# A change to a kernel

A Trainium2 kernel in Tile for eight cores. Each change is traced through the code before it is run; then its result is given, and at the end why.

## The inputs

From the reference program:

~~~python
kernel_name = 'mk_vit_tower_d1_tok_img768_r4_6ebbcb'
~~~

The reference program's inputs, by name, type and shape, before any split over the cores:

~~~text
x: bfloat16 [32, 3, 96, 96]
L0_tok_W: bfloat16 [192, 768]
L0_tok_b: bfloat16 [192]
L0_attn_w_norm1: bfloat16 [192]
L0_attn_W_in: bfloat16 [384, 192]
L0_attn_W_gate: bfloat16 [384, 192]
L0_attn_W_xproj: bfloat16 [128, 384]
L0_attn_W_dt: bfloat16 [384, 96]
L0_attn_b_dt: bfloat16 [384]
L0_attn_A_log: bfloat16 [384, 16]
L0_attn_D_skip: bfloat16 [384]
L0_attn_W_out: bfloat16 [192, 384]
L0_attn_w_ffn_norm: bfloat16 [192]
L0_attn_W_up: bfloat16 [512, 192]
L0_attn_W_gate_ffn: bfloat16 [512, 192]
L0_attn_W_down: bfloat16 [192, 512]
L0_ffn_scale: bfloat16 [192]
L0_ffn_gate_w: bfloat16 [16, 192]
L0_ffn_gate_b: bfloat16 [16]
L0_ffn_w1: bfloat16 [16, 192, 384]
L0_ffn_b1: bfloat16 [16, 384]
L0_ffn_w2: bfloat16 [16, 192, 192]
L0_ffn_b2: bfloat16 [16, 192]
~~~

## The kernel

This version passes the check below.

~~~python
from contextlib import ExitStack
import math
from concourse import mybir
import concourse.bass as bass
from concourse.masks import make_identity
from concourse.libnrt import PhysicalAddress, get_dma_mask_from_physical, logical_to_physical_core_id
BF = mybir.dt.bfloat16
F32 = mybir.dt.float32
A = mybir.AluOpType
F = mybir.ActivationFunctionType
E = mybir.EngineType
NT = 144
SPLIT = ((0, 3), (3, 3), (6, 3), (9, 3), (12, 2), (14, 2))
NDG = 9
ONE2 = 1.0019375085830688
ALPHA = 1.702
CL = 7.0 * ALPHA
SMAX = CL / (1.0 + math.exp(-CL))
LNEXP = "natural_log_exp_and_others"
KK = (96, 98)
def input_shard_spec():
    return {"x": (("core_a", "core_b", "hbm"), None, None, None)}
def kernel(tc, ins, outs):
    nc = tc.nc
    ins = {k: v[tuple(slice(None) for _ in v.shape)] for k, v in ins.items()}
    outs = [v[tuple(slice(None) for _ in v.shape)] for v in outs]
    act = nc.scalar.activation
    vec = nc.vector
    gp = nc.gpsimd
    mm = nc.tensor.matmul
    tr = nc.tensor.transpose
    with ExitStack() as st:
        cp = st.enter_context(tc.sbuf_pool(name="const", bufs=1))
        pp = st.enter_context(tc.psum_pool(name="ps", bufs=1))
        st.enter_context(tc.manual_schedule(engines={E.Activation, E.PE, E.DVE, E.Pool}))
        def S(shape, dt, name):
            return cp.tile(shape, dt, name=name)
        nbk = [0]
        def bank(dt=F32, tag="bk"):
            bufs = 3 if tag == "bk" else 1
            nbk[0] += 1
            return pp.tile([128, 512 if dt == F32 else 1024], dt, name=f"{tag}{nbk[0]}", tag=tag, bufs=bufs)
        x_sb = S([72, 1536], BF, "x_sb")
        xsrc = ins["x"].rearrange("b c (hp py) w -> (b c hp) (py w)", py=16)
        wt_sb = S([128, 2, 768], BF, "wt_sb")
        nc.sync.dma_start(out=wt_sb[0:96], in_=ins["L0_tok_W"].rearrange("(j p) d -> p j d", p=96))
        nc.scalar.dma_start(out=x_sb[:, 0:768], in_=xsrc[:, 0:768])
        nc.sync.dma_start(out=x_sb[:, 768:1536], in_=xsrc[:, 768:1536])
        alog = S([128, 3, 16], BF, "alog")
        nc.sync.dma_start(out=alog[:], in_=ins["L0_attn_A_log"].rearrange("(p j) s -> p j s", j=3))
        wdt = S([128, 3, 96], BF, "wdt")
        nc.scalar.dma_start(out=wdt[:], in_=ins["L0_attn_W_dt"].rearrange("(p j) d -> p j d", j=3))
        wx = S([128, 384], BF, "wx")
        nc.scalar.dma_start(out=wx[:], in_=ins["L0_attn_W_xproj"])
        junk = S([128, 256], BF, "junk")
        xp = S([128, 2, 6, 128], BF, "xp")
        brow = S([128, 192], BF, "brow")
        browc = S([128, 192], BF, "browc")
        bmc = S([128, 1], BF, "bmc")
        nwmb = S([128, 6], BF, "nwmb")
        bdt = S([128, 384], BF, "bdt")
        ident = S([128, 128], BF, "ident")
        vec.memset(junk[:].bitcast(F32), 0.0)
        make_identity(nc, ident[:])
        gp.memset(wt_sb[96:128].bitcast(F32), 0.0)
        vec.memset(xp[64:128].bitcast(F32), 0.0)
        ones = S([128, NT], BF, "ones")
        vec.memset(ones[:], 1.0)
        vec.memset(bdt[:].bitcast(F32), 0.0)
        vec.memset(browc[:].bitcast(F32), 0.0)
        vec.memset(bmc[:], 0.0)
        nc.sync.dma_start(out=brow[0:1, :], in_=ins["L0_tok_b"].unsqueeze(0))
        wga = S([128, 3, 192], BF, "wga")
        nc.sync.dma_start(out=wga[:], in_=ins["L0_attn_W_gate"].rearrange("(p j) d -> p j d", j=3))
        win = S([128, 3, 192], BF, "win")
        nc.sync.dma_start(out=win[:], in_=ins["L0_attn_W_in"].rearrange("(p j) d -> p j d", j=3))
        wn1 = S([96, 2], BF, "wn1")
        nc.sync.dma_start(out=wn1[:], in_=ins["L0_attn_w_norm1"].rearrange("(j p) -> p j", p=96))
        nc.sync.dma_start(out=bdt[0:1, :], in_=ins["L0_attn_b_dt"].unsqueeze(0))
        dsk = S([128, 3], BF, "dsk")
        nc.sync.dma_start(out=dsk[:], in_=ins["L0_attn_D_skip"].rearrange("(p j) -> p j", j=3))
        wout = S([96, 2, 384], BF, "wout")
        nc.sync.dma_start(out=wout[:], in_=ins["L0_attn_W_out"].rearrange("(j p) d -> p j d", p=96))
        wgf = S([128, 4, 192], BF, "wgf")
        nc.sync.dma_start(out=wgf[:], in_=ins["L0_attn_W_gate_ffn"].rearrange("(p j) d -> p j d", j=4))
        wup = S([128, 4, 192], BF, "wup")
        nc.sync.dma_start(out=wup[:], in_=ins["L0_attn_W_up"].rearrange("(p j) d -> p j d", j=4))
        wdn = S([96, 2, 512], BF, "wdn")
        nc.sync.dma_start(out=wdn[:], in_=ins["L0_attn_W_down"].rearrange("(j p) d -> p j d", p=96))
        wfn = S([96, 2], BF, "wfn")
        nc.sync.dma_start(out=wfn[:], in_=ins["L0_attn_w_ffn_norm"].rearrange("(j p) -> p j", p=96))
        scl = S([96, 2], BF, "scl")
        nc.sync.dma_start(out=scl[:], in_=ins["L0_ffn_scale"].rearrange("(j p) -> p j", p=96))
        gw = S([16, 192], BF, "gw")
        nc.sync.dma_start(out=gw[:], in_=ins["L0_ffn_gate_w"])
        b2 = S([128, 256], BF, "b2")
        fold = S([128, 64], BF, "fold")
        cst = S([128, 4], F32, "cst")
        for i, v in enumerate((1e-11, 1e-5, 1e-6, 1e-10)):
            vec.memset(cst[:, i:i + 1], v)
        eps_n1, eps_ln, eps_f, eps_t = (cst[:, i:i + 1] for i in range(4))
        bc = S([128, NT], BF, "bc")
        id32 = S([96, 96], F32, "id32")
        vec.memset(bc[:].bitcast(F32), 0.0)
        wT = S([128, NT], BF, "wT")
        wra = S([128, 2, 128], BF, "wra")
        gp.memset(wra[:].bitcast(F32), 0.0)
        repl = S([128, 16, 8], BF, "repl")
        gwT = S([98, 2, 16], BF, "gwT")
        tT = S([98, 2, NT], BF, "tT")
        w1 = S([98, 2, 2, 3072], BF, "w1")
        w2 = S([128, 24, 192], BF, "w2")
        gp.memset(b2[:].bitcast(F32), 0.0)
        gp.memset(gwT[96:98, :, :], 0.0)
        gp.memset(tT[96:98, 1, :], 1.0)
        vec.memset(w1[96:98, 1, 0, :].bitcast(F32), 0.0)
        gp.memset(w1[96:98, 1, 1, :].bitcast(F32), ONE2)
        nc.sync.dma_start(out=b2[0:16, 0:192], in_=ins["L0_ffn_b2"])
        nc.sync.dma_start(out=gwT[96:97, 1, :], in_=ins["L0_ffn_gate_b"].unsqueeze(0))
        for gl in range(2):
            for kk in range(2):
                nc.sync.dma_start(
                    out=w1[0:96, kk, gl, :].rearrange("p (e f) -> p e f", e=16),
                    in_=ins["L0_ffn_w1"][:, kk * 96:(kk + 1) * 96, gl * 192:(gl + 1) * 192].rearrange("e p f -> p e f"),
                )
            nc.sync.dma_start(out=w1[96:97, 1, gl, :].rearrange("p (e f) -> p e f", e=16), in_=ins["L0_ffn_b1"][:, gl * 192:(gl + 1) * 192].unsqueeze(0))
        nc.sync.dma_start(out=w2[:], in_=ins["L0_ffn_w2"].rearrange("e i h -> (e i) h").rearrange("(p k) h -> p k h", k=24))
        at = {}
        for (s0, n) in SPLIT:
            for j in range(3):
                at[(s0, n, j)] = S([128, 2, n, 72], BF, f"a{s0}_{j}")
                gp.memset(at[(s0, n, j)][:].rearrange("p h s (b l) -> p (h s b) l", l=36)[:, :, 0], 0.0)
        gp.tensor_copy(id32[:], ident[0:96, 0:96])
        gp.tensor_tensor(fold[:], ident[:, 0:64], ident[:, 64:128], A.add)
        gp.tensor_copy(repl[:], ident[:, 0:16].unsqueeze(2).to_broadcast([128, 16, 8]))
        dbank = pp.tile([128, 512], F32, name="dbank", tag="dum", bufs=1)
        nwarm = [0]
        def warm(n, cols=256):
            for _ in range(n):
                mm(dbank[:, 0:cols], junk[:, 0:128], junk[:, 0:cols], start=(nwarm[0] == 0), stop=False, skip_group_check=True)
                nwarm[0] += 1
        yp2 = dbank[:, 256:256 + NT]
        def mean(v, l, r):
            mm(dbank[0:72, 400 + v:401 + v], l, r, start=False, stop=False, skip_group_check=True)
        def flat(t):
            return t.rearrange("p a b -> p (a b)")
        def j2(t):
            return t.rearrange("p (j t) -> p j t", j=2)
        def bc2(t):
            return t.unsqueeze(1).to_broadcast([96, 2, NT])
        def js(j):
            return slice(j * NT, (j + 1) * NT)
        def colsum(src, tag="bx"):
            ps = bank(tag=tag)
            for j in range(2):
                mm(ps[0:96, 0:NT], ones[0:96, 0:96], src[:, js(j)], start=(j == 0), stop=(j == 1))
            return ps
        def lnn(ps, scale, bias, nm):
            l = S([96, NT], F32, nm)
            act(l[:], ps[0:96, 0:NT], F.Ln, scale=scale, bias=bias[0:96, :])
            return l
        def prepT(name, src, nj, pin, ncol, kt, rows, st=None, tag="bk"):
            dst = S([rows, ncol, nj * pin], BF, name)
            pb = bank(BF, tag=tag)
            for k in range(ncol):
                for j in range(nj):
                    o = k * nj * pin + j * pin
                    sv = src[:, j, k * kt:(k + 1) * kt] if st is None else src[:, j, k::st]
                    tr(pb[0:kt, o:o + pin], sv, ident[0:pin, 0:pin])
            return dst, pb
        nc.scalar.preload_act_table_set(LNEXP)
        warm(11)
        xT = S([128, 2, 432], BF, "xT")
        wtT = S([128, 2, 3, 192], BF, "wtT")
        xv = x_sb[:].rearrange("q (y w x) -> q y w x", y=16, w=6)
        nwm = S([128, 6], F32, "nwm")
        Am = S([128, 48], F32, "Am")
        def xperm(hf):
            pv = xp[0:72, hf].rearrange("q w (y x) -> q w y x", x=16)
            sv = xv[:, hf * 8:(hf + 1) * 8].rearrange("q y w x -> q w y x")
            vec.tensor_copy(pv, sv)
        def xtr(hf):
            pb = bank(BF, tag=("bx", "y")[hf])
            for w in range(6):
                tr(pb[:, w * 72:(w + 1) * 72], xp[:, hf, w, :], ident[:, 0:72])
            return pb
        wms = bank(tag="aux")
        wbk = [bank(BF), bank(BF)]
        for hf in range(2):
            for c in range(3):
                for j in range(2):
                    k0 = c * 256 + hf * 128
                    o = hf * 3 + c
                    mm(wms[:, o:o + 1], wt_sb[0:96, j, k0:k0 + 128], ones[0:96, 0:1], start=(j == 0), stop=(j == 1))
        def wtr(hf):
            for c in range(3):
                for j in range(2):
                    o = c * 192 + j * 96
                    k0 = c * 256 + hf * 128
                    tr(wbk[hf][:, o:o + 96], wt_sb[:, j, k0:k0 + 128], ident[:, 0:96])
        xperm(0)
        vec.tensor_scalar(nwm[:], wms[:, 0:6], -1.0 / 192, None, A.mult)
        xperm(1)
        act(Am[:], flat(alog[:]), F.Exp)
        vec.tensor_scalar(Am[:], Am[:], -1.0, None, A.mult)
        wtr(0)
        xpb0 = xtr(0)
        wtr(1)
        for c in range(3):
            act(wtT[:, 0, c, :], wbk[0][:, c * 192:(c + 1) * 192], F.Identity, bias=nwm[:, c:c + 1])
        bsm = S([1, 2], F32, "bsm")
        vec.reduce_sum(bsm[:, 0:1], brow[0:1, :], axis=mybir.AxisListType.X)
        vec.tensor_copy(xT[:, 0, :], xpb0[:, 0:432])
        vec.tensor_tensor(wtT[:, 1], wbk[1][:, 0:576].rearrange("p (c h) -> p c h", c=3), nwm[:, 3:6].unsqueeze(2).to_broadcast([128, 3, 192]), A.add)
        vec.tensor_scalar(bsm[:, 1:2], bsm[:, 0:1], -1.0 / 192, None, A.mult)
        vec.tensor_scalar(browc[0:1, :], brow[0:1, :], bsm[:, 1:2], None, A.add)
        xpb1 = xtr(1)
        act(xT[:, 1, :], xpb1[:, 0:432], F.Copy)
        wgaT, pbg = prepT("wgaT", wga, 3, 128, 2, 96, 96, tag="hc2")
        act(flat(wgaT[:]), pbg[0:96, 0:768], F.Copy)
        act(nwmb[:], nwm[:], F.Copy)
        act(bmc[0:1, :], bsm[:, 1:2], F.Copy)
        hps = bank()
        for hf in range(2):
            xr = xT[:, hf, :].rearrange("p (v c q) -> p c q v", v=2, c=3)
            for c in range(3):
                for j in range(2):
                    mm(hps[0:96, js(j)], wtT[:, hf, c, j * 96:(j + 1) * 96], xr[:, c], start=(hf == 0 and c == 0 and j == 0), stop=False, skip_group_check=True)
        for j in range(2):
            mm(hps[0:96, js(j)], browc[:, j * 96:(j + 1) * 96], ones[:], start=False, stop=True, skip_group_check=True)
        dg = S([128, NDG, 3, 128], BF, "dg")
        ddg = S([128, 3, 128], BF, "ddg")
        DV = ((8, 2), (8, 1), (8, 0), (7, 2))
        def diag(s, j):
            c = j * 16 + s
            if (s, j) in DV:
                vec.tensor_scalar(dg[:, s, j, :], ident[:], Am[:, c:c + 1], None, A.mult)
            else:
                gp.tensor_tensor(dg[:, s, j, :], ident[:], Am[:, c:c + 1].to_broadcast([128, 128]), A.mult)
        diag(*DV[3])
        diag(*DV[2])
        diag(*DV[1])
        diag(*DV[0])
        sq = S([96, 2 * NT], BF, "sq")
        act(sq[:], hps[0:96, 0:288], F.Square)
        wdtT, pbd = prepT("wdtT", wdt, 3, 128, 1, 96, 96, tag="bx")
        wxT = S([128, 3, 32], BF, "wxT")
        pbx = bank(BF, tag="aux")
        for k in range(3):
            tr(pbx[:, k * 128:(k + 1) * 128], wx[:, k::3], ident[:])
        vec.tensor_copy(wdtT[:, 0, :], pbd[0:96, 0:384])
        vec.tensor_copy(wxT[:], pbx[:, 0:384].rearrange("p (k r) -> p k r", k=3)[:, :, 96:128])
        vps = colsum(sq[:], "bk")
        hcw = S([96, 2 * NT], F32, "hcw")
        for j in range(2):
            vec.tensor_scalar(hcw[:, js(j)], hps[0:96, js(j)], wn1[:, j:j + 1], None, A.mult)
        winT, pbi = prepT("winT", win, 3, 128, 2, 96, 96, tag="y")
        vec.tensor_copy(flat(winT[:]), pbi[0:96, 0:768])
        pms = []
        def pmat(k):
            pm = bank(tag=("aux", "bk", "hc2")[k])
            mm(pm[:, 0:384], wx[0:96, k::3], wdtT[:, 0, :], start=True, stop=True)
            pms.append(pm)
        mT = S([128, 3, 384], BF, "mT")
        ln1 = lnn(vps, (1 + 1e-6) / 192, eps_n1, "ln1")
        rn = S([96, NT], F32, "rn")
        act(rn[:], ln1[:], F.Exp, scale=-0.5)
        nc.scalar.preload_act_table(F.Sigmoid)
        for k in range(3):
            pmat(k)
        warm(6)
        hn = S([96, 2 * NT], BF, "hn")
        vec.tensor_tensor(j2(hn[:]), j2(hcw[:]), bc2(rn[:]), A.mult)
        hc = S([96, 2 * NT], F32, "hc")
        vec.tensor_copy(mT[:, 1, :], pms[1][:, 0:384])
        vec.tensor_copy(mT[:, 2, :], pms[2][:, 0:384])
        vsb = S([96, NT], F32, "vsb")
        ru = S([96, NT], F32, "ru")
        gps = bank(tag="bx")
        zps = bank(tag="y")
        for (ps, w) in ((gps, wgaT), (zps, winT)):
            for j in range(3):
                for k in range(2):
                    mm(ps[:, js(j)], w[:, k, j * 128:(j + 1) * 128], hn[:, js(k)], start=(k == 0), stop=(k == 1))
        sg = (S([128, NT], F32, "sg0"), S([128, 288], F32, "sg1"))
        z = S([128, 432], BF, "z")
        jparts = (slice(0, NT), slice(NT, 3 * NT))
        for sl, t in zip(jparts, sg):
            act(t[:], gps[:, sl], F.Sigmoid)
        act(mT[:, 0, :], pms[0][:, 0:384], F.Copy)
        nc.scalar.preload_act_table_set(LNEXP)
        def mkddg(j):
            vec.tensor_scalar(ddg[:, j, :], ident[:], dsk[:, j:j + 1], None, A.mult)
        mkddg(0)
        mkddg(1)
        vec.tensor_tensor(z[:, jparts[0]], zps[:, jparts[0]], sg[0][:], A.mult)
        vec.tensor_tensor(z[:, jparts[1]], zps[:, jparts[1]], sg[1][:], A.mult)
        vec.tensor_copy(vsb[:], vps[0:96, 0:NT])
        vec.tensor_copy(hc[:], hps[0:96, 0:288])
        for s in range(NDG):
            for j in range(3):
                if (s, j) not in DV:
                    diag(s, j)
        warm(4)
        dps0 = bank(tag="bx")
        dps12 = bank(tag="hc2")
        dps = (dps0[:, 0:NT], dps12[:, 0:NT], dps12[:, NT:2 * NT])
        def mdps(k, j):
            mm(dps[j], mT[:, k, j * 128:(j + 1) * 128], z[:, js(k)], start=False, stop=(k == 2), skip_group_check=True)
        for j in range(3):
            mm(dps[j], bdt[:, j::3], ones[:], start=(j < 2), stop=False, skip_group_check=True)
        for j in range(3):
            mdps(0, j)
        for j in range(3):
            mdps(1, j)
            mdps(2, j)
        bbp = bank(tag="y")
        for i in range(3):
            for k in range(3):
                mm(bbp[:, js(i)], wxT[:, k, i:i + 1].to_broadcast([128, 128]), z[:, js(k)], start=(k == 0), stop=(k == 2))
        xps = bank(tag="aux")
        for k in range(3):
            mm(xps[0:32, 0:NT], wxT[:, k, :], z[:, js(k)], start=(k == 0), stop=(k == 2))
        btp = bank()
        for h in range(2):
            for k in range(3):
                mm(btp[0:72, h * 16:(h + 1) * 16], z[:, k * NT + h * 72:k * NT + (h + 1) * 72], wxT[:, k, 0:16], start=(k == 0), stop=(k == 2))
        bt = S([72, 2, 16], F32, "bt")
        Bd = S([72, 2, 16, 72], BF, "Bd")
        def mkbd(s0, n):
            gp.tensor_tensor(
                Bd[:, :, s0:s0 + n, :],
                ident[0:72, 0:72].unsqueeze(1).unsqueeze(1).to_broadcast([72, 2, n, 72]),
                bt[:, :, s0:s0 + n].unsqueeze(3).to_broadcast([72, 2, n, 72]),
                A.mult,
            )
        def mkbda(s):
            for h in range(2):
                act(Bd[:, h, s, :], ident[0:72, 0:72], F.Copy, scale=bt[:, h, s:s + 1])
        dmn = S([128, 432], F32, "dmn")
        del_ = S([128, 432], F32, "del_")
        dt = S([128, 432], BF, "dt")
        dtz = S([128, 432], BF, "dtz")
        Bb = S([128, 2, 3, 72], BF, "Bb")
        Cb = S([128, 2, 16, 72], BF, "Cb")
        vec.tensor_scalar(dmn[:, jparts[0]], dps[0], 30.0, None, A.min)
        vec.tensor_scalar(dmn[:, jparts[1]], dps12[:, 0:288], 30.0, None, A.min)
        def bcast(lo, k):
            pb = bank()
            for i in range(k):
                mm(pb[:, js(i)], ident[:, lo + i:lo + i + 1].to_broadcast([128, 128]), bc[:], start=True, stop=True)
            dst = Cb[:, :, lo - 16:lo - 16 + k, :].rearrange("p h s t -> p s h t")
            act(dst, pb[:, 0:k * NT].rearrange("p (s h t) -> p s h t", s=k, h=2), F.Copy)
        mkddg(2)
        s0_, s1_ = jparts
        act(dmn[:, s0_], dmn[:, s0_], F.Exp)
        act(del_[:, s0_], dmn[:, s0_], F.Ln, bias=1.0)
        act(dmn[:, s1_], dmn[:, s1_], F.Exp)
        act(bc[0:32, :], xps[0:32, 0:NT], F.Copy)
        act(del_[:, s1_], dmn[:, s1_], F.Ln, bias=1.0)
        act(Bb[:].rearrange("p h s t -> p s h t"), bbp[:, 0:432].rearrange("p (s h t) -> p s h t", s=3, h=2), F.Copy)
        yps = bank(tag="y")
        ydst = (yps[:, 0:NT], yps[:, NT:2 * NT], yp2)
        vec.tensor_tensor(dt[:, s0_], dps[0], del_[:, s0_], A.max)
        vec.tensor_copy(flat(bt[:]), btp[0:72, 0:32])
        vec.tensor_tensor(dtz[:, s0_], dt[:, s0_], z[:, s0_], A.mult)
        vec.tensor_tensor(dt[:, s1_], dps12[:, 0:288], del_[:, s1_], A.max)
        chunks = [(s0, n, j) for (s0, n) in SPLIT for j in range(3)]
        def exps(c):
            s0, n, j = c
            if s0 < NDG:
                pb = bank()
                pv = pb[:, 0:n * NT].rearrange("p (h s t) -> p h s t", h=2, s=n)
                for i in range(n):
                    mm(pv[:, :, i, :], dg[:, s0 + i, j, :], dt[:, js(j)].rearrange("p (h t) -> p h t", h=2), start=True, stop=True)
                act(at[c][:].rearrange("p h s (b l) -> p (h s b) l", l=36)[:, :, 1:36], pb[:, 0:n * NT].rearrange("p (q l) -> p q l", l=36)[:, :, 1:36], F.Exp)
            else:
                dv = dt[:, js(j)].rearrange("p (h b l) -> p h b l", h=2, l=36)[:, :, :, 1:36]
                for s in range(n):
                    av = at[c][:, :, s, :].rearrange("p h (b l) -> p h b l", l=36)[:, :, :, 1:36]
                    act(av, dv, F.Exp, scale=Am[:, j * 16 + s0 + s:j * 16 + s0 + s + 1])
        bx, hs = {}, {}
        dtT = S([72, 2, 384], BF, "dtT")
        def f4(t):
            return t.rearrange("p h s t -> p (h s t)")
        def mkdtT():
            pb = bank(BF)
            for j in range(3):
                for h in range(2):
                    tr(pb[0:72, h * 384 + j * 128:h * 384 + (j + 1) * 128], dtz[:, j * NT + h * 72:j * NT + (h + 1) * 72], ident[:])
            act(flat(dtT[:]), pb[0:72, 0:768], F.Copy)
        def mkbx(c, eng):
            s0, n, j = c
            t = S([128, 2, n, 72], BF, f"bx{s0}_{j}")
            dv = dtz[:, js(j)].rearrange("p (h t) -> p h t", h=2).unsqueeze(2).to_broadcast([128, 2, n, 72])
            eng.tensor_tensor(t[:], dv, Bb[:, :, s0:s0 + n, :], A.mult)
            bx[c] = f4(t[:])
        def pebx(i):
            s0, n, j = c = C[i]
            pb = bank(tag="bx" if i % 2 else ("hc2" if i < 12 else "bk"))
            for h in range(2):
                mm(pb[:, h * n * 72:(h + 1) * n * 72], dtT[:, h, j * 128:(j + 1) * 128], Bd[:, h, s0:s0 + n, :].rearrange("p s t -> p (s t)"), start=True, stop=True)
            bx[c] = pb[:, 0:n * NT]
        def scan(c):
            s0, n, j = c
            hs[c] = S([128, 2, n, 72], BF, f"hs{s0}_{j}")
            vec.tensor_tensor_scan(f4(hs[c][:]), f4(at[c][:]), bx[c], 0.0, A.mult, A.add)
        def mkhc(c, eng, h=slice(0, 2)):
            s0, n, j = c
            eng.tensor_tensor(hs[c][:, h], hs[c][:, h], Cb[:, h, s0:s0 + n, :], A.mult)
        def ymm(c):
            s0, n, j = c
            for s in range(n):
                mm(ydst[j].rearrange("p (h t) -> p h t", h=2), ident[:], hs[c][:, :, s, :], start=False, stop=(s0 + s == 15), skip_group_check=True)
        def nbc(t, i):
            return t[:, i:i + 1].to_broadcast([128, 96])
        def acc2(out, l, r, start=False, stop=False):
            mm(out, l, r, start=start, stop=stop, skip_group_check=True)
        u3 = S([96, 2 * NT], F32, "u3")
        def uchain():
            gp.tensor_tensor(j2(u3[:]), j2(hc[:]), bc2(ru[:]), A.mult)
        preps = {}
        cs = bank(tag="aux")
        nws = S([128, 7], F32, "nws")
        nwsb = S([128, 7], BF, "nwsb")
        def prep(i):
            if i == 0:
                for k in range(3):
                    for j in range(2):
                        mm(cs[:, k:k + 1], wout[:, j, k::3], ones[0:96, 0:1], start=(j == 0), stop=(j == 1))
                for k in range(4):
                    for j in range(2):
                        mm(cs[:, 3 + k:4 + k], wdn[:, j, k::4], ones[0:96, 0:1], start=(j == 0), stop=(j == 1))
                act(nws[:], cs[:, 0:7], F.Copy, scale=-1.0 / 192)
                act(nwsb[:], cs[:, 0:7], F.Copy, scale=-1.0 / 192)
            elif i == 1:
                preps["woutT"], pb = prepT("woutT", wout, 2, 96, 3, 128, 128, st=3)
                act(flat(preps["woutT"][:]), pb[:, 0:576], F.Copy)
            elif i == 2:
                preps["wgfT"], pb = prepT("wgfT", wgf, 4, 128, 2, 96, 96)
                act(flat(preps["wgfT"][:]), pb[0:96, 0:1024], F.Copy)
            elif i == 3:
                preps["wupT"], pb = prepT("wupT", wup, 4, 128, 2, 96, 96)
                preps["wupP"] = pb
            elif i == 4:
                preps["wdnT"], pb = prepT("wdnT", wdn, 2, 96, 4, 128, 128, st=4)
                for k in range(4):
                    vec.tensor_scalar(preps["wdnT"][:, k, :], pb[:, k * 192:(k + 1) * 192], nws[:, 3 + k:4 + k], None, A.add)
            elif i == 5:
                pb = bank(BF)
                for k in range(2):
                    tr(pb[0:96, k * 16:(k + 1) * 16], gw[:, k * 96:(k + 1) * 96], ident[0:16, 0:16])
                vec.tensor_copy(flat(gwT[0:96]), pb[0:96, 0:32])
        C = chunks
        warm(4)
        exps(C[0])
        warm(2)
        mkbx(C[0], vec)
        vec.tensor_tensor(dtz[:, s1_], dt[:, s1_], z[:, s1_], A.mult)
        mkbx(C[1], vec)
        scan(C[0])
        exps(C[1])
        exps(C[2])
        bcast(16, 3)
        mkdtT()
        exps(C[3])
        warm(8)
        mkbd(3, 3)
        mkbx(C[2], gp)
        mkbd(9, 3)
        mkbd(12, 4)
        pebx(3)
        pebx(4)
        bcasts = {0: (19, 3), 2: (22, 3), 4: (25, 3), 6: (28, 2), 8: (30, 2)}
        prep_at = {8: 0, 13: 1, 14: 2, 16: 3}
        dve_hc = (0, 14, 16, 17)
        pend = []
        def open_post(q):
            if q == 0:
                acc2(ops[0:96, 0:288], id32[:], u3[:], start=True)
            else:
                acc2(H2, id32[:], v3[:], start=True)
        def xmean(v):
            for hf in range(2):
                for c in range(3):
                    o = v * 216 + c * 72
                    mean(v, xT[:, hf, o:o + 72], nwmb[:, hf * 3 + c:hf * 3 + c + 1])
            mean(v, ones[:, 0:72], bmc[:])
        nC = len(C)
        for i, c in enumerate(C):
            if i > 0:
                scan(c)
            if i in (0, 1, 2):
                mkbda(6 + i)
            if i == 2:
                for j in range(3):
                    mm(ydst[j], ddg[:, j, :], z[:, js(j)], start=(j == 0), stop=False, skip_group_check=True)
            if i >= 1:
                if i - 1 == nC - 2:
                    pend.append((i + 3, i - 1))
                elif i - 1 in dve_hc:
                    mkhc(C[i - 1], vec)
                    pend.append((i + 1, i - 1))
                else:
                    mkhc(C[i - 1], gp)
                    pend.append((i + 3, i - 1))
            if i + 2 < nC and i + 2 > 4:
                pebx(i + 2)
            if i in bcasts:
                bcast(*bcasts[i])
            if i + 4 < nC:
                exps(C[i + 4])
            if i == 6:
                l2 = S([96, NT], F32, "ln2")
                act(l2[:], vsb[:], F.Ln, scale=1.0 / 192, bias=eps_ln[0:96, :])
                act(ru[:], l2[:], F.Exp, scale=-0.5)
            if i == 9:
                uchain()
            for q in [q for q in pend if q[0] <= i]:
                ymm(C[q[1]])
                pend.remove(q)
            if i in prep_at:
                prep(prep_at[i])
            if i == 12:
                ops = bank(tag="aux")
                open_post(0)
            if i in (7, 10):
                xmean((7, 10).index(i))
            warm((1, 1, 1, 1, 1, 1, 1, 1, 1, 1, 1, 0, 0, 0, 0, 0, 0, 0)[i])
        mkhc(C[-2], vec)
        mkhc(C[-1], vec)
        hc2p = bank(tag="hc2")
        H2 = hc2p[0:96, 0:288]
        v3 = S([96, 2 * NT], F32, "v3")
        vec.tensor_tensor(v3[:], u3[:], hc[:], A.add)
        ybv = [S([128, NT], BF, f"yb{j}") for j in range(3)]
        for q in pend:
            ymm(C[q[1]])
        act(ybv[1][:], ydst[1], F.Copy)
        act(ybv[0][:], ydst[0], F.Copy)
        ymm(C[-1])
        vec.tensor_copy(ybv[2][:], yp2)
        def wup_evac(k):
            act(preps["wupT"][:, k, :], preps["wupP"][0:96, k * 512:(k + 1) * 512], F.Copy)
        wup_evac(0)
        prep(4)
        woutT, wgfT, wupT, wdnT = (preps[k] for k in ("woutT", "wgfT", "wupT", "wdnT"))
        def yout(k):
            for j in range(2):
                acc2(ops[0:96, js(j)], woutT[:, k, j * 96:(j + 1) * 96], ybv[k][:], stop=(k == 2))
        def yout2(k):
            for j in range(2):
                acc2(hc2p[0:96, js(j)], woutT[:, k, j * 96:(j + 1) * 96], ybv[k][:])
                acc2(hc2p[0:96, js(j)], nbc(nwsb, k), ybv[k][:])
            for v in range(2):
                mean(v, ybv[k][:, v::2], nwsb[:, k:k + 1])
        yout(1)
        yout(0)
        yout(2)
        open_post(2)
        sq1 = S([96, 2 * NT], BF, "sq1")
        act(sq1[:], ops[0:96, 0:288], F.Square)
        wup_evac(1)
        xw1 = S([96, 2 * NT], F32, "xw1")
        for j in range(2):
            vec.tensor_scalar(xw1[:, js(j)], ops[0:96, js(j)], wfn[:, j:j + 1], None, A.mult)
        fps = colsum(sq1[:])
        yout2(0)
        yout2(1)
        ln3 = lnn(fps, 1.0 / 192, eps_f, "ln3")
        rf = S([96, NT], F32, "rf")
        act(rf[:], ln3[:], F.Exp, scale=-0.5)
        nc.scalar.preload_act_table(F.Silu)
        hf_ = S([96, 2 * NT], BF, "hf_")
        vec.tensor_tensor(j2(hf_[:]), j2(xw1[:]), bc2(rf[:]), A.mult)
        yout2(2)
        prep(5)
        ff = S([128, 4, NT], BF, "ff")
        fbk = {}
        for half in range(2):
            for (nm, w, tag) in (("g", wgfT, "bk"), ("u", wupT, ("bk", "aux")[half])):
                fbk[nm, half] = bank(tag=tag)
        for nm, w in (("g", wgfT), ("u", wupT)):
            for half in range(2):
                for i in range(2):
                    m0 = (half * 2 + i) * 128
                    for k in range(2):
                        mm(fbk[nm, half][:, js(i)], w[:, k, m0:m0 + 128], hf_[:, js(k)], start=(k == 0), stop=(k == 1))
        gs = [S([128, 288], BF, f"gs{half}") for half in range(2)]
        for half in range(2):
            act(gs[half][:], fbk["g", half][:, 0:288], F.Silu)
        vec.tensor_tensor(flat(ff[:, 0:2, :]), fbk["u", 0][:, 0:288], gs[0][:], A.mult)
        for i in range(2):
            vec.tensor_tensor(ff[:, 2 + i, :], fbk["u", 1][:, js(i)], gs[1][:, js(i)], A.mult)
        nc.scalar.preload_act_table_set(LNEXP)
        for k in range(4):
            for j in range(2):
                acc2(hc2p[0:96, js(j)], wdnT[:, k, j * 96:(j + 1) * 96], ff[:, k, :], stop=(k == 3))
        for k in range(4):
            for v in range(2):
                mean(v, ff[:, k, v::2], nwsb[:, 3 + k:4 + k])
        sq2 = S([96, 2 * NT], BF, "sq2")
        act(sq2[:], H2, F.Square)
        hcw2 = S([96, 2 * NT], F32, "hcw2")
        for j in range(2):
            vec.tensor_scalar(hcw2[:, js(j)], hc2p[0:96, js(j)], scl[:, j:j + 1], None, A.mult)
        h2s = S([96, 2 * NT], F32, "h2s")
        vec.tensor_copy(h2s[:], H2)
        v2 = colsum(sq2[:])
        ln4 = lnn(v2, (1 + 1e-5) / 192, eps_t, "ln4")
        rt = S([96, NT], F32, "rt")
        act(rt[:], ln4[:], F.Exp, scale=-0.5)
        ln5 = lnn(v2, 1.0 / 192, eps_ln, "ln5")
        ru2 = S([96, NT], F32, "ru2")
        act(ru2[:], ln5[:], F.Exp, scale=-0.5)
        nc.scalar.preload_act_table(F.Silu)
        for j in range(2):
            vec.tensor_tensor(tT[0:96, j, :], hcw2[:, js(j)], rt[:], A.mult)
        res = S([96, 2 * NT], F32, "res")
        gp.tensor_tensor(j2(res[:]), j2(h2s[:]), bc2(ru2[:]), A.mult)
        resb = S([96, 2 * NT], BF, "resb")
        gp.tensor_tensor(resb[:], res[:], h2s[:], A.add)
        mneg = S([72, 2], F32, "mneg")
        warm(8)
        ag, SL = {}, {}
        sv_, lv_ = {}, {}
        TG = ("bk", "bk", "bk", "bx", "hc2", "aux")
        POOL_G = (0, 1, 2, 4, 5)
        ubk = {}
        def upmm(g, gl, km):
            if (g, gl) not in ubk:
                ubk[g, gl] = bank(tag=TG[(2 * g + gl) % 6])
            ps = ubk[g, gl]
            for i, (m, k) in enumerate(km):
                mm(ps[:, js(m)], w1[0:KK[k], k, gl, g * 3 + m::24], tT[0:KK[k], k, :], start=(k == 0 and m == 0), stop=(k == 1), skip_group_check=True)
        MK = [(m, k) for m in range(3) for k in range(2)]
        KM = [(m, k) for k in range(2) for m in range(3)]
        def up(g, parts=(0, 1)):
            for gl in parts:
                if (g, gl) != (0, 0):
                    upmm(g, gl, MK)
                ps = ubk[g, gl]
                if gl == 0:
                    sv_[g] = S([128, 432], BF, f"sl{g}")
                    act(sv_[g][:], ps[:, 0:432], F.Silu, scale=ALPHA)
                else:
                    lv_[g] = S([128, 432], BF, f"lc{g}")
                    act(lv_[g][:], ps[:, 0:432], F.Copy, scale=1.0 / ALPHA)
        def clipl(g):
            vec.tensor_scalar(lv_[g][:], lv_[g][:], 8.0 / ALPHA, -6.0 / ALPHA, A.min, A.max)
        def glu(g):
            SL[g] = S([128, 432], BF, f"SL{g}")
            if g == 7:
                vec.scalar_tensor_tensor(SL[g][:], sv_[g][:], SMAX, lv_[g][:], A.min, A.mult)
            else:
                (gp if g in POOL_G else vec).tensor_tensor(SL[g][:], sv_[g][:], lv_[g][:], A.mult)
        def mins(g):
            vec.tensor_scalar(sv_[g][:], sv_[g][:], SMAX, None, A.min)
        upmm(0, 0, KM)
        lps = bank(tag="aux")
        for hf in range(2):
            for k in range(2):
                mm(lps[0:72, hf * 16:(hf + 1) * 16], tT[0:KK[k], k, hf * 72:(hf + 1) * 72], gwT[0:KK[k], k, :], start=(k == 0), stop=(k == 1))
        vec.tensor_scalar(mneg[:], dbank[0:72, 400:402], -1.0, None, A.mult)
        lg = S([72, 2, 16], F32, "lg")
        vec.tensor_copy(flat(lg[:]), lps[0:72, 0:32])
        m8 = S([72, 2, 8], F32, "m8")
        for hf in range(2):
            vec.max(out=m8[:, hf, :], in_=lg[:, hf, :])
        dd = S([72, 2, 16], F32, "dd")
        vec.tensor_tensor(dd[:], lg[:], m8[:, :, 0:1].to_broadcast([72, 2, 16]), A.subtract)
        th = S([72, 2, 16], F32, "th")
        act(th[:], dd[:], F.Tanh, scale=0.5)
        mk = S([72, 2, 16], F32, "mk")
        vec.tensor_tensor(mk[:], lg[:], m8[:, :, 3:4].to_broadcast([72, 2, 16]), A.is_ge)
        up(0)
        nu = S([72, 2, 16], F32, "nu")
        vec.scalar_tensor_tensor(nu[:], th[:], 1.0, mk[:], A.add, A.mult)
        de = S([72, 2, 16], F32, "de")
        vec.tensor_scalar(de[:], th[:], -1.0, 1.0, A.mult, A.add)
        vec.reciprocal(de[:], de[:])
        mins(0)
        vec.tensor_tensor(nu[:], nu[:], de[:], A.mult)
        sm = S([72, 2], F32, "sm")
        vec.reduce_sum(sm[:], nu[:], axis=mybir.AxisListType.X)
        clipl(0)
        vec.reciprocal(sm[:], sm[:])
        vec.tensor_tensor(wra[0:72, :, 0:16], nu[:], sm[:].unsqueeze(2).to_broadcast([72, 2, 16]), A.mult)
        wbs = S([128, NT], BF, "wbs")
        def agm(g, eng=vec):
            ag[g] = S([128, 3, NT], BF, f"ag{g}")
            eng.tensor_tensor(ag[g][:], SL[g][:].rearrange("p (m t) -> p m t", m=3), wbs[:].unsqueeze(1).to_broadcast([128, 3, NT]), A.mult)
        def c64(t, b, w, l, stop=False):
            acc2(acc[t][b * 64:(b + 1) * 64, 0:NT], w, l, stop=stop)
        odd = []
        def down(g):
            for m in range(3):
                for b in range(2):
                    c64(0, b, w2[:, g * 3 + m, b * 64:(b + 1) * 64], ag[g][:, m, :], stop=(g == 5 and m == 2))
            odd.extend((g, m) for m in range(3))
            while len(odd) >= 2 or (odd and g == 5):
                q, m = odd.pop(0)
                b = nd[0] % 2
                nd[0] += 1
                c64(1, b, w2[:, q * 3 + m, 128:192], ag[q][:, m, :], stop=(nd[0] >= 20))
                if odd:
                    q, m = odd.pop(0)
                    b = nd[0] % 2
                    nd[0] += 1
                    c64(1, b, w2[:, q * 3 + m, 128:192], ag[q][:, m, :], stop=(nd[0] >= 20))
        nd = [0]
        up(1)
        up(2)
        up(3)
        wTp = bank(tag="y")
        for hf in range(2):
            mm(wTp[:, hf * 72:(hf + 1) * 72], wra[:, hf, :], ident[:, 0:72], start=True, stop=True)
        up(4, (0,))
        glu(0)
        mins(1)
        clipl(1)
        glu(1)
        vec.tensor_copy(wT[:], wTp[:, 0:NT])
        mins(2)
        clipl(2)
        glu(2)
        acc = {}
        def openacc(j, tag):
            acc[j] = bank(tag=tag)
            acc2(acc[j][:, 0:NT], b2[:, j * 128:(j + 1) * 128], wT[:], start=True)
        mm(dbank[:, 0:NT], flat(repl[:]), wT[:], start=False, stop=False, skip_group_check=True)
        up(4, (1,))
        vec.tensor_copy(wbs[:], dbank[:, 0:NT])
        openacc(0, "y")
        up(5)
        up(6)
        up(7, (1, 0))
        mins(3)
        clipl(3)
        agm(0)
        glu(3)
        mins(4)
        clipl(4)
        glu(4)
        agm(1)
        mins(5)
        clipl(5)
        glu(5)
        agm(3)
        agm(2)
        mins(6)
        clipl(6)
        agm(4)
        agm(5, gp)
        glu(6)
        clipl(7)
        agm(6)
        glu(7)
        agm(7)
        openacc(1, "hc2")
        opb = [bank(), bank()]
        for hf in range(2):
            for j in range(2):
                mm(opb[hf][0:72, j * 96:(j + 1) * 96], resb[:, j * NT + hf:(j + 1) * NT:2], ident[0:96, 0:96], start=(j == 0), stop=False, skip_group_check=True)
        for g in (0, 1, 3, 2, 4, 6, 5):
            down(g)
        fin = S([128, 2, NT], BF, "fin")
        vec.tensor_copy(fin[:, 0, :], acc[0][:, 0:NT])
        act(fin[:, 1, :], acc[1][:, 0:NT], F.Copy)
        for m in range(3):
            for hf in range(2):
                mm(opb[hf][0:72, 0:192], ag[7][:, m, hf::2], w2[:, 21 + m, :], start=False, stop=False, skip_group_check=True)
        for hf in range(2):
            mm(opb[hf][0:72, 0:128], fin[:, 0, hf::2], ident[:], start=False, stop=False, skip_group_check=True)
            mm(opb[hf][0:72, 128:192], fin[:, 1, hf::2], fold[:], start=False, stop=True, skip_group_check=True)
        mine = S([72, 384], BF, "mine")
        act(mine[:, 0:192], opb[0][0:72, 0:192], F.Identity, bias=mneg[:, 0:1])
        vec.tensor_scalar(mine[:, 192:384], opb[1][0:72, 0:192], mneg[:, 1:2], None, A.add)
        PC = ((0, 24), (24, 48), (48, 72))
        every = S([72, 8, 384], BF, "every")
        def phys(lg, node):
            return logical_to_physical_core_id(lg, node, trn_type="TRN2")
        ev = [every[lo:hi] for (lo, hi) in PC]
        with tc.collective(replica_groups=[list(range(8))], shared_outs=[every[:]], sems=len(PC)) as cc:
            for arm in tc.SwitchCoreId([E.Pool], n=256):
                r = arm.logical % 8
                base = arm.logical - r
                dst = phys(base, arm.node_id_4)
                masks = [get_dma_mask_from_physical(phys(base + q, arm.node_id_4), dst) for q in range(8)]
                pa = PhysicalAddress.from_phys(dst, node_id=arm.node_id_4)
                if r:
                    gp.memset(every[:].bitcast(F32), 0.0)
                for h, (lo, hi) in enumerate(PC):
                    cc.remote_dma(ev[h][:, r, :], mine[lo:hi, :], remote_sem=cc.sems[h], pid=pa.pnc, routing_id=pa.rid, dma_engine_mask=masks[r])
                if r == 0:
                    for h in range(len(PC)):
                        cc.wait_inc(cc.sems[h], sum(m.bit_count() for m in masks), acquire=[ev[h]])
        odst = outs[0].rearrange("b n h -> (b n h)").rearrange("(r p f) -> p r f", r=8, p=72)
        for h, (lo, hi) in enumerate(PC):
            (nc.sync, nc.scalar, nc.sync)[h].dma_start(out=odst[lo:hi], in_=ev[h])
~~~

## The check

Each version is built for the chip and then run in the instruction-level simulator with its race detector on. The run must end, and the outputs must be finite and agree with the reference within bounds. A version can fail by a data race, a semaphore race, a deadlock, NaN or inf, wrong values, a read of memory that it has not written, or a refusal by the build. The simulator fills memory that was never written with NaN and refuses most reads of bytes that still belong to an earlier tile. Tile gives a tile its slot at its first write; tiles of one tag take their slots in the order in which the code first writes them, while other ready work may be reordered; a deadlock over slots is found when the kernel is built.

## Change 1, to the kernel above

~~~diff
--- before.py
+++ after.py
@@ -131,7 +131,6 @@
                 at[(s0, n, j)] = S([128, 2, n, 72], BF, f"a{s0}_{j}")
                 gp.memset(at[(s0, n, j)][:].rearrange("p h s (b l) -> p (h s b) l", l=36)[:, :, 0], 0.0)
         gp.tensor_copy(id32[:], ident[0:96, 0:96])
-        gp.tensor_tensor(fold[:], ident[:, 0:64], ident[:, 64:128], A.add)
         gp.tensor_copy(repl[:], ident[:, 0:16].unsqueeze(2).to_broadcast([128, 16, 8]))
         dbank = pp.tile([128, 512], F32, name="dbank", tag="dum", bufs=1)
         nwarm = [0]
@@ -141,7 +140,9 @@
                 nwarm[0] += 1
         yp2 = dbank[:, 256:256 + NT]
         def mean(v, l, r):
-            mm(dbank[0:72, 400 + v:401 + v], l, r, start=False, stop=False, skip_group_check=True)
+            (ps_, pn), (st, _) = l.ap
+            l = type(l)(l.tensor, l.offset, [(ps_, pn), (8 * st, 2), (st, 64)])
+            mm(dbank[:, 400 + v:401 + v], l, r, start=False, stop=False, skip_group_check=True)
         def flat(t):
             return t.rearrange("p a b -> p (a b)")
         def j2(t):
@@ -620,7 +621,8 @@
         gp.tensor_tensor(j2(res[:]), j2(h2s[:]), bc2(ru2[:]), A.mult)
         resb = S([96, 2 * NT], BF, "resb")
         gp.tensor_tensor(resb[:], res[:], h2s[:], A.add)
-        mneg = S([72, 2], F32, "mneg")
+        gp.tensor_tensor(fold[:], ident[:, 0:64], ident[:, 64:128], A.add)
+        mneg = S([128, 2], F32, "mneg")
         warm(8)
         ag, SL = {}, {}
         sv_, lv_ = {}, {}
@@ -661,7 +663,7 @@
         for hf in range(2):
             for k in range(2):
                 mm(lps[0:72, hf * 16:(hf + 1) * 16], tT[0:KK[k], k, hf * 72:(hf + 1) * 72], gwT[0:KK[k], k, :], start=(k == 0), stop=(k == 1))
-        vec.tensor_scalar(mneg[:], dbank[0:72, 400:402], -1.0, None, A.mult)
+        vec.tensor_scalar(mneg[:], dbank[:, 400:402], -1.0, None, A.mult)
         lg = S([72, 2, 16], F32, "lg")
         vec.tensor_copy(flat(lg[:]), lps[0:72, 0:32])
         m8 = S([72, 2, 8], F32, "m8")
@@ -759,23 +761,29 @@
         agm(7)
         openacc(1, "hc2")
         opb = [bank(), bank()]
-        for hf in range(2):
-            for j in range(2):
-                mm(opb[hf][0:72, j * 96:(j + 1) * 96], resb[:, j * NT + hf:(j + 1) * NT:2], ident[0:96, 0:96], start=(j == 0), stop=False, skip_group_check=True)
+        def half(t, o, hf, b):
+            return t[:, o + hf + 16 * b:o + hf + 16 * b + 127:2]
+        HB = [(hf, b) for hf in range(2) for b in range(2)]
+        for j in range(2):
+            for hf, b in HB:
+                mm(opb[hf][b * 64:(b + 1) * 64, j * 96:(j + 1) * 96], half(resb, j * NT, hf, b), ident[0:96, 0:96], start=(j == 0), stop=False, skip_group_check=True)
         for g in (0, 1, 3, 2, 4, 6, 5):
             down(g)
         fin = S([128, 2, NT], BF, "fin")
         vec.tensor_copy(fin[:, 0, :], acc[0][:, 0:NT])
         act(fin[:, 1, :], acc[1][:, 0:NT], F.Copy)
+        a7, fi = flat(ag[7]), flat(fin)
         for m in range(3):
-            for hf in range(2):
-                mm(opb[hf][0:72, 0:192], ag[7][:, m, hf::2], w2[:, 21 + m, :], start=False, stop=False, skip_group_check=True)
+            for hf, b in HB:
+                mm(opb[hf][b * 64:(b + 1) * 64, 0:192], half(a7, m * NT, hf, b), w2[:, 21 + m, :], start=False, stop=False, skip_group_check=True)
         for hf in range(2):
-            mm(opb[hf][0:72, 0:128], fin[:, 0, hf::2], ident[:], start=False, stop=False, skip_group_check=True)
-            mm(opb[hf][0:72, 128:192], fin[:, 1, hf::2], fold[:], start=False, stop=True, skip_group_check=True)
-        mine = S([72, 384], BF, "mine")
-        act(mine[:, 0:192], opb[0][0:72, 0:192], F.Identity, bias=mneg[:, 0:1])
-        vec.tensor_scalar(mine[:, 192:384], opb[1][0:72, 0:192], mneg[:, 1:2], None, A.add)
+            for b in range(2):
+                mm(opb[hf][b * 64:(b + 1) * 64, 0:128], half(fi, 0, hf, b), ident[:], start=False, stop=False, skip_group_check=True)
+            for b in range(2):
+                mm(opb[hf][b * 64:(b + 1) * 64, 128:192], half(fi, NT, hf, b), fold[:], start=False, stop=True, skip_group_check=True)
+        mine = S([128, 384], BF, "mine")
+        act(mine[:, 0:192], opb[0][:, 0:192], F.Identity, bias=mneg[:, 0:1])
+        vec.tensor_scalar(mine[:, 192:384], opb[1][:, 0:192], mneg[:, 1:2], None, A.add)
         PC = ((0, 24), (24, 48), (48, 72))
         every = S([72, 8, 384], BF, "every")
         def phys(lg, node):
@@ -791,7 +799,7 @@
                 if r:
                     gp.memset(every[:].bitcast(F32), 0.0)
                 for h, (lo, hi) in enumerate(PC):
-                    cc.remote_dma(ev[h][:, r, :], mine[lo:hi, :], remote_sem=cc.sems[h], pid=pa.pnc, routing_id=pa.rid, dma_engine_mask=masks[r])
+                    cc.remote_dma(ev[h][:, r, :], mine[lo + (56 if lo >= 36 else 0):hi + (56 if lo >= 36 else 0), :], remote_sem=cc.sems[h], pid=pa.pnc, routing_id=pa.rid, dma_engine_mask=masks[r])
                 if r == 0:
                     for h in range(len(PC)):
                         cc.wait_inc(cc.sems[h], sum(m.bit_count() for m in masks), acquire=[ev[h]])
~~~

### Trace

1. Hunks in order.
 - `fold` on Pool is removed from the setup.
 - `mean` rebuilds its stationary AP as `[(ps_, pn), (8*st, 2), (st, 64)]` and writes `dbank[:, 400+v]` on 128 partitions instead of 72.
 - `fold` is re-added after `resb`. `mneg` becomes [128,2].
 - The read of `dbank[:, 400:402]` covers 128 partitions.
 - The `opb` matmuls of `resb`, `ag[7]` and `fin` write two 64-partition blocks, selected by `half`.
 - `mine` becomes [128,384]. Its two evacuations cover 128 partitions.
 - The `remote_dma` source is shifted by 56 when `lo >= 36`. No tag or semaphore changes.

2. `fold`. Its inputs are `ident[:, 0:64]` and `ident[:, 64:128]`, written by `make_identity` at the start and never rewritten. Its only readers are the `fold[:]` matmuls after `fin`. The new write is traced after `resb` and long before those matmuls, so the Pool-to-PE dependency is recorded. Both inputs are SBUF, which is legal on Pool. Neighbours are the `resb` add before and the Pool `glu(0)` multiply after. Neither reads `fold`, and `fold` reads neither. Only Pool time moves.

3. `mean`, AP shape. The four callers pass `xT[:, hf, o:o+72]`, `ones[:, 0:72]`, `ybv[k][:, v::2]` and `ff[:, k, v::2]`. Each leaves a partition dim and one free dim, so the two-way unpack of `l.ap` works. The name `st` is local, so the ExitStack is untouched. For step 1, column 64+i reads element 8+i, and the last is 8+63 = 71. For step 2 the last is v + 16 + 126 = v + 142, so 143 at v = 1, inside 144. For `xT` at v=1, c=2: o = 360, last 431, inside 432. Nothing leaves the row.

4. Is that AP legal as a stationary operand? It has dim 0 with the tensor's row step, then two small steps and 128 columns in all. The Trainium skill on SBUF says partitions come from dim 0 alone and later dims are element steps, which this keeps. A repeated source element is only read. The printed code has moving operands with two free dims (`xr[:, c]`) but no stationary one with two. Whether the builder wants a flat lhsT is not visible, and no printed line forbids it. The weights are bf16 and the output has 128 partitions × 1 column, which matches 2×64.

5. Could the hand-built AP lose its dependency? It keeps `l.tensor`, by which accesses are tracked. Moreover, the `yout` and `yout2` `acc2` calls read `ybv[k]`, the `acc2` over `ff[:, k, :]` runs over all k, and the `hps` matmuls read `xT`, all on PE before the means and after their own waits. None of these tiles is rewritten.

6. has_written in `dbank`. The first `warm` matmul has start=True and writes [:, 0:256] on 128 partitions, clearing the bank's bits in four quadrants. Nothing later in `dbank` uses start: `ymm` and ddg on `yp2` (j=2) use `start=(j == 0)`, which is False. The first `xmean` at i=7 writes column 400 with bits clear on all 128 partitions: overwrite. i=10 does the same for 401. Later means add. Partitions 72..127 are thus fully written before `dbank[:, 400:402]` is read, and previously nobody read them.

7. `mneg` values. Partition p<64 holds row q=p. Partition 64+i holds row q=8+i. `xmean` columns run over q for parity v, matching token 2q+v. VectorE reads one PSUM input and writes SBUF: legal. The ScalarE bias is `mneg[:, 0:1]`, 128 partitions against 128.

8. `half`. The slice start..start+127 step 2 gives 64 elements. hf=0, b=0, o=0: 0,2,…,126. hf=1, b=1, o=144 (`resb`, `fin` second half): 161,…,287 of 288. hf=1, b=1, o=288 (`ag[7]`): 305,…,431 of 432. Block b=1 begins at token 16+hf, so q=8, agreeing with `mean`. `flat(ag[7])` and `flat(fin)` call `rearrange` on the tile object without `[:]`. The printed code elsewhere writes `[:]` or a slice first. Tensors are described as offering rearrange directly, so this is a small risk, not a fault found. Reusing the name `half` is harmless: the loops over `half` are earlier.

9. `opb` start bits. j=0: (hf,b) each start=True on columns 0:96. b=0 covers quadrants 0 and 1, b=1 quadrants 2 and 3, so the second start does not clear the first's bits. j=1 with start False on columns 96:192 finds clear bits and overwrites. `ag[7]` then adds N=192 over all set columns, m=0..2. `fin` adds 0:128 and 128:192. Every quadrant and column 0:192 is written before evacuation.

10. Operand rules there. K=96 or 128, M=64, output start 0 or 64: a column tile at a legal 0/32/64/96 position, as `c64` already does. All operands start at partition 0, so there is a single row tile and two column tiles may share a bank. In `fin`, `ident[:]` is [128,128] with N=128; `fold[:]` has N=64 for 128:192. `fold` sums the two partition halves of `acc[1]`: correct for 192 features.

11. Tag slots. `opb` takes two "bk" banks at the same place in the code as before. No bank call moved.

12. Evacuation. ACT reads `opb[0][:, 0:192]` and DVE reads `opb[1][:, 0:192]`, different banks. `mine` is written in full on 128 partitions.

13. Remote source. lo=0: rows 0..23 at partitions 0..23. lo=24: 24<36, shift 0, partitions 24..47, in block 0 (below 64). lo=48: shift 56, partitions 104..127, which hold q = 8 + (40..63) = 48..71. Destination `ev[2]` has 24 partitions and the source has 24. Masks, semaphores and `wait_inc` sums are unchanged, so byte and increment counts stand.

14. Does anything read partitions 72..127 wrongly, or need 64..71 as before? Rows 64..71 come only from piece 2 through partitions 120..127. Closed by `mine[lo + (56 if lo >= 36 else 0)...`.

15. Weighing. Values, bits, bounds and order all trace through. The riskiest new access is the two-block stationary AP in `mean`, closed for values by `(8 * st, 2), (st, 64)` ending at element 71. What remains is builder acceptance of that AP and of `rearrange` on a bare tile. The forecast is a pass, with a build refusal as the main alternative.

Verdict before the run: it passes the check (chance of passing: 82 in 100).

### Result

The version was refused by the build.

~~~text
AssertionError: matmul: the stationary operand (lhsT) lowers to [[864, 128], [8, 2], [1, 64]], which must be a [K, M] pattern with exactly one free dimension (got 3 dims including the partition dim); slice or rearrange lhsT so its free dims merge (the compiler back end: "RHS AP can only have one free dimension")
~~~

## Trying a fix

The message refuses a stationary operand `[[864, 128], [8, 2], [1, 64]]`. A row of `xT` holds 2 × 432 = 864 elements, so this is `xT[:, hf, o:o + 72]` as rebuilt in `mean`, reached first through `xmean`. The pairs `(8 * st, 2), (st, 64)` make two free dimensions: 64 columns from element 0 and 64 from element 8. They overlap, so no single step describes them, and a stationary operand may have only one. The rebuilding line set it off; every caller of `mean` passes through it. A repair that keeps the change's layout has to fill both 64-partition blocks of `dbank` from one-dimension operands. Two matmuls do so, with `l` sliced at 0 and 8 and outputs at partitions 0 and 64. `half` already yields one free dimension, so its calls need no mending.

~~~diff
--- before.py
+++ after.py
@@ -141,7 +141,6 @@
         yp2 = dbank[:, 256:256 + NT]
         def mean(v, l, r):
-            (ps_, pn), (st, _) = l.ap
-            l = type(l)(l.tensor, l.offset, [(ps_, pn), (8 * st, 2), (st, 64)])
-            mm(dbank[:, 400 + v:401 + v], l, r, start=False, stop=False, skip_group_check=True)
+            for b in range(2):
+                mm(dbank[b * 64:(b + 1) * 64, 400 + v:401 + v], l[:, b * 8:b * 8 + 64], r, start=False, stop=False, skip_group_check=True)
         def flat(t):
             return t.rearrange("p a b -> p (a b)")
~~~

Each slice keeps one free dimension, with step 1 or 2, and the second ends at column 71 as before. Blocks 0 and 64 cover separate quadrants whose bits the first `warm` cleared, so first writes overwrite and later ones add. All operands start at partition 0, so no row tiles mix. The remaining risks were hidden by the early refusal: `flat(ag[7])` on a bare tile, and the remote send whose source and destination partitions now differ. A pass is likelier. Chance of passing: 83 in 100.

The patched version passed the check.

The pass confirms that one free dimension per stationary operand is enough, and that the build also takes `flat(ag[7])` and the shifted remote send. The patch cures the fault and adds no order. It gives up the single matmul per `mean` call, and both 64-partition blocks stay. No other printed place needs mending. No run tested any other hunk alone, and the patched version was not run on a chip.

## Why change 1 failed

The rule comes from the build's message: the free dimensions of `lhsT` must merge into one. Two of them merge only if the outer step equals the inner step times the inner count. Here that product is 64 times `st`, against an outer step of 8 times `st`, so every caller of `mean` falls under it. Before the change, `mean` passed on its callers' plain or stepped slices, each with one free dimension.

On a chip. The build refuses this version, so no program exists and nothing reaches a chip.

The trace in hindsight. Step 4 is where the forecast slipped. It noticed that no printed stationary operand has two free dimensions, and then took "no printed line forbids it" as leave to go on. The shape could be tested on the page: the two blocks overlap and cannot merge. The stationary operands of the passing kernel are runs, stepped slices such as `w1[0:KK[k], k, gl, g * 3 + m::24]` or broadcast columns, and `flat(repl[:])` is flattened first. The change's own `half` uses one matmul per block. That pattern pointed to a refusal, though only the builder's rule makes it certain.

Step 15 named acceptance of this access pattern as a risk but ranked it below a pass. Step 8's doubt about `rearrange` on a bare tile was left open by the first build, which stopped at the earlier `mean`. The patched version passed with `flat(ag[7])` and `flat(fin)` in it, so the doubt was unfounded. Step 6 misquotes one line: `ymm` passes `start=False` outright, and only the `ddg` matmuls use `start=(j == 0)`. Its conclusion stands. The counts in steps 3, 8 and 13 hold: last element 71, `half` ending at 287 and 431, and source partitions 104 to 127.

To carry over. When a change hands a matmul without DoubleRow a hand-built or reshaped stationary operand, check that its free dims merge into one (outer step = inner step × inner count); overlapping blocks with a nonzero step never do, and one matmul per block or a copy into a flat tile first is a way out.
